# A change to a kernel

A Trainium2 kernel in raw Bass. Each change is traced through the code before it is run; then its result is given, and at the end why.

## The inputs

From the reference program:

~~~python
kernel_name = 'mk_conv_attn_hybrid_d2_conv_nhwc128_r2_903b48'
~~~

The reference program's inputs, by name, type and shape:

~~~text
x: float32 [16, 32, 32, 64]
L0_conv_gn_scale: float32 [64]
L0_conv_gn_bias: float32 [64]
L0_conv_wq: float32 [64, 64]
L0_conv_bq: float32 [64]
L0_conv_wk: float32 [64, 64]
L0_conv_bk: float32 [64]
L0_conv_wv: float32 [64, 64]
L0_conv_bv: float32 [64]
L0_conv_wo: float32 [64, 64]
L0_conv_bo: float32 [64]
L1_attn_Wq: float32 [64, 64]
L1_attn_Wk: float32 [64, 64]
L1_attn_Wv: float32 [64, 64]
L1_ffn_gate_w: float32 [32, 64]
L1_ffn_gate_b: float32 [32]
L1_ffn_weight1: float32 [32, 65, 256]
L1_ffn_weight2: float32 [32, 257, 64]
~~~

## The kernel

This version passes the check below. Parts that the changes do not touch are left out, as marked.

~~~python
from contextlib import ExitStack
import numpy as np
import concourse.bass as bass
from concourse import mybir
ALU = mybir.AluOpType
ACT = mybir.ActivationFunctionType
AX = mybir.AxisListType
F32 = mybir.dt.float32
F32R = mybir.dt.float32r
BF16 = mybir.dt.bfloat16
B, S, C = 16, 1024, 64
P = 128
NT = S // P
NJ = NT // 2
HALF = S // 2
E, HID, TOPK = 32, 256, 8
GROUP = 4
SCALE = float(C) ** -0.5
EPS_GN, EPS_LN = 1e-6, 1e-5
MASKED = -1e30
KROWS = C + NT
NEG_HUGE = -3e38
NST, NP = 3, 4
BG = 4
UNITS_1 = [(t, a, 0) for t in range(NT) for a in range(2)]
UNITS_2 = [(t, a, j0) for t in range(NT) for a, j0 in ((0, (t + 1) // 2), (1, t // 2)) if j0 < NJ]
UNITS = {1: UNITS_1, 2: UNITS_2}
PIECES_1 = [(c, h, NJ) for c in range(NT) for h in range(2)]
# ... lines 29 to 40 stand in the diff
    "p1.tr": ["tr", "xt", "bn", "ag"], "p1.g1": ["mm", "gv", "d", "d2"],
    "p1.g2": ["mm", "ve", "rstd", "a", "ma", "b"], "p1.h": ["hf", "hh", "la", "lb", "hi"],
# ... lines 43 to 54 stand in the diff
LOOP_FIRST, LOOP_TRIPS = 2, 6
LAST = B
def main_runs(ph, i):
    return i < B if ph == 1 else i >= 1
def pieces_image(ph, i):
    n = i - 1 if ph == 1 else i + 1
    return n, 0 <= n < B
class Image:
    def __init__(self, first, trip=None):
        self.first, self.trip = first, trip
        self.parity = first % 2
    def __add__(self, k):
        return Image(self.first + k, self.trip)
    @property
    def value(self):
        return self.first if self.trip is None else self.trip * 2 + self.first
def count_increments():
    counts, at = {}, {}
    def inc(sem, key, by=1):
        at[sem] = at.get(sem, 0) + by
        counts[sem, key] = at[sem]
    def side(name, n):
        for step in STEPS[name]:
            inc(CHAIN[name[:2]], (name, n, step))
# ... lines 79 to 88 left out
    for i in range(0, B + 1):
        for ph in (1, 2):
# ... lines 91 to 93 left out
            if run:
# ... lines 95 to 97 left out
                for t in range(NT):
                    inc("values_done", (ph, n, t))
                    inc("rows_added", (ph, n, t))
                inc("out_copied", (ph, n))
                if ph == 1:
                    inc("bias_added", n)
# ... lines 104 to 106 left out
                    inc("maxima_taken", (3 - ph, m, p))
            for slot in sorted(SIDES[ph]):
                for name, d in SIDES[ph][slot]:
                    if 0 <= i + d < B:
                        side(name, i + d)
            if ph == 1 and 0 <= i - 2:
# ... lines 113 to 119 stand in the diff
COUNTS = count_increments()
def done(sem, *key):
    image = next((k for k in key if isinstance(k, Image)), None)
    flat = lambda n: tuple(n if isinstance(k, Image) else k for k in key)
    at = lambda n: COUNTS[sem, flat(n) if len(key) > 1 else n]
    if image is None:
        return COUNTS[sem, key]
    first = at(image.first)
    if image.trip is None:
        return first
    step = at(image.first + 2) - first
    for k in range(LOOP_TRIPS):
        assert at(image.first + 2 * k) == first + k * step, (sem, key)
    return image.trip * step + first
def earlier(sem, *key, back=1):
    v = done(sem, *key)
    image = next((k for k in key if isinstance(k, Image)), None)
# ... lines 137 to 139 left out
def exists(sem, *key):
    flat = tuple(k.first if isinstance(k, Image) else k for k in key)
    return (sem, flat if len(flat) > 1 else flat[0]) in COUNTS
# ... lines 143 to 150 left out
        sb = lambda name, shape, dt=F32: whole.enter_context(nc.sbuf_tensor(name, shape, dt))
# ... lines 152 to 158 left out
def attention_part(nc, ctx, g):
    (x, xv, logits_dram, t2_dram, u_all, ident_f, gate_b_sb) = (
        g[k] for k in ("x", "xv", "logits_dram", "t2_dram", "u_all", "ident_f", "gate_b_sb"))
    def sb(name, shape, dt=F32):
        return ctx.enter_context(nc.sbuf_tensor(name, shape, dt))
# ... lines 164 to 167 left out
    scores = ps("scores", [P, NST, HALF])
    maxima_in = ps("maxima_in", [P, 2, HALF])
    values_out = ps("values_out", [P, HALF])
    proj_ps = ps("proj_ps", [P, HALF])
    fin_ps = ps("fin_ps", [P, HALF])
    keys = {s: [sb(f"keys{s}{q}", [P, S], F32R) for q in range(2)] for s in (1, 2)}
    keys_hi = {s: [sb(f"keys_hi{s}{q}", [KROWS, S], F32R) for q in range(2)] for s in (1, 2)}
# ... lines 175 to 177 left out
    prob_sum = {s: sb(f"prob_sum{s}", [P, S]) for s in (1, 2)}
    maxima = {s: sb(f"maxima{s}", [P, NT, 2]) for s in (1, 2)}
    neg_max = {s: sb(f"neg_max{s}", [P, NT]) for s in (1, 2)}
    x_sb = [sb(f"x_sb{q}", [P, NT, C]) for q in range(2)]
    x_bias = sb("x_bias", [P, NT, C])
    t1 = [sb(f"t1{q}", [P, NT, C]) for q in range(2)]
# ... lines 184 to 192 stand in the diff
    h_stack = sb("h_stack", [P, S], F32R)
    bn = sb("bn", [P, 6])
# ... lines 195 to 208 stand in the diff
    rows = sb("rows", [1, 2, C])
    bias_out = sb("bias_out", [P, C])
    ones_f = sb("ones_f", [P, P])
    minus_half = sb("minus_half", [P, NT])
    chan = sb("chan", [P, 4])
    bv_col = sb("bv_col", [C, 1])
# ... lines 215 to 220 left out
    names = ["x_loaded", "scores_ready", "exp_done", "values_done", "rows_added", "out_copied", "bias_added",
             "maxima_ready", "maxima_taken", "proj_step", "fin_step", "norm_step", "block_stored",
             "const_loaded", "zeroed", "const_step"]
    (x_loaded, scores_ready, exp_done, values_done, rows_added, out_copied, bias_added, maxima_ready,
     maxima_taken, proj_step, fin_step, norm_step, block_stored, const_loaded, zeroed, const_step) = [
# ... lines 226 to 271 left out
    def key_cols(t):
        c = (t % 2) * HALF + (t // 2) * P
        return slice(c, c + P)
    @block.sync
    def _(sp):
        sp.dma_start(x_sb[0][:, :, :], xv[0]).then_inc(x_loaded, 16)
        for dst, src in const_loads:
            sp.dma_start(dst, src).then_inc(const_loaded, 16)
            if dst is const_loads[0][0]:
                pass
        sp.dma_start(x_sb[1][:, :, :], xv[1]).then_inc(x_loaded, 16)
        def held(value):
            return value if isinstance(value, int) else sp.snap(value)
        def image_of(ap, at):
            return ap[at] if isinstance(at, int) else ap[bass.ds(at, 1)].squeeze(0)
        def emit(i):
            if i.first >= 2:
                store(i + (-2))
            if i.first + 2 < B:
                at = held((i + 2).value)
# ... lines 292 to 298 stand in the diff
            sp.dma_start(u_dst, u_sb[:, :, :].rearrange("p t c -> p (t c)")).then_inc(block_stored, 16)
            sp.dma_start(image_of(t2_dram, at), t2[:, :, :].rearrange("p t c -> p (t c)")).then_inc(block_stored, 16)
            sp.wait_ge(fin_step, logits_there)
            sp.dma_start(image_of(logits_dram, at), logits[0:E, :]).then_inc(block_stored, 16)
        iterations(sp, emit)
        store(Image(B - 1))
        sp.wait_ge(block_stored, 48 * B)
    @block.tensor
    def _(pe):
        def transposes(dst, src):
            for j in range(NJ):
                mm = pe.transpose(dst[:, j * P:(j + 1) * P],
                                  src[:, 2 * j:2 * j + 2, :].rearrange("p t c -> p (t c)"), ident_f[:, :])
            return mm
        def project(w, src, a):
            pe.matmul(proj_ps[:, :], w_lo[w][:, :], src[:, a * HALF:(a + 1) * HALF], start=True, stop=False)
            return pe.matmul(proj_ps[:, :], w_hi[w][:, :], src[:, a * HALF:(a + 1) * HALF], start=False, stop=True)
        def side(name, n):
            q = n.parity
            first = STEPS[name][0]
            if name[:2] in ("p1", "p2"):
                for v in earlier("proj_step", name, n, "tr" if name.endswith("tr") else "mm") if name != "p1.h" else []:
                    pe.wait_ge(proj_step, v)
                if name == "p1.tr":
                    pe.wait_ge(x_loaded, done("x_loaded", "x", n))
                    transposes(proj_ps, x_sb[q]).then_inc(proj_step, 1)
                elif name == "p1.g1":
# ... lines 326 to 337 stand in the diff
            elif name in ("f1.rs", "f2.rs"):
                s = int(name[1])
# ... lines 340 to 361 stand in the diff
                    pe.wait_ge(fin_step, v)
                pe.matmul(fin_ps[0:2 * E, :], gate_bd[:, :], ut[:, :], start=True, stop=True).then_inc(fin_step, 1)
            elif name in ("r1", "r2"):
                s = int(name[1])
                for v in earlier("fin_step", name, n, "tr"):
                    pe.wait_ge(fin_step, v)
                pe.matmul(fin_ps[C:KROWS, 0:P], neg_max[s][:, :], ident_f[:, :], start=True, stop=True).then_inc(fin_step, 1)
        def piece(s, n, p):
            c, h, w = PIECES[s][p]
            q = n.parity
            if p == 0:
                pe.wait_ge(proj_step, done("proj_step", "p1.kb" if s == 1 else "p2.qb", n, "k2"))
# ... lines 374 to 379 left out
            pe.matmul(maxima_in[:, p % 2, 0:w * P], queries[s][q][:, c * P:(c + 1) * P],
                      keys[s][q][:, h * HALF:h * HALF + w * P], start=not diagonal, stop=True,
                      skip_group_check=diagonal).then_inc(maxima_ready, 1)
        def score(s, n, u):
            t, a, j0 = UNITS[s][u]
            q = n.parity
            lo, hi = cols(UNITS[s][u])
# ... lines 387 to 398 left out
        def values(s, n, t):
            v_sb = x_sb[n.parity] if s == 1 else normed[n.parity]
            us = [u for u, unit in enumerate(UNITS[s]) if unit[0] == t]
            if t == 0:
                for v in earlier("out_copied", s, n):
                    pe.wait_ge(out_copied, v)
            pe.wait_ge(exp_done, done("exp_done", s, n, us[-1]))
            for u in us:
                _, a, j0 = UNITS[s][u]
                lo, hi = cols(UNITS[s][u])
                mm = pe.matmul(values_out[a * C:(a + 1) * C, j0 * P:HALF], v_sb[:, t, :], probs[:, t % NP, lo:hi],
                               start=t == 0, stop=t == NT - 1, skip_group_check=True)
            mm.then_inc(values_done, 1)
# ... lines 412 to 415 left out
        pe.matmul(fin_ps[:, 2 * C:2 * C + P], a_w[:, 0, :], a_w[:, 1, :], start=True, stop=True).then_inc(const_step, 1)
        pe.wait_ge(const_step, 4)
        pe.matmul(fin_ps[:, 0:C], ones_f[0:1, :], rows[:, 1, :], start=True, stop=True).then_inc(const_step, 1)
# ... lines 419 to 427 left out
        def emit(i):
            for ph in (1, 2):
                n = i if ph == 1 else i + (-1)
                before = (2, i + (-2)) if ph == 1 else (1, i)
                for u, run in slots(ph, i):
# ... lines 433 to 442 left out
                    for name, m in sides(ph, i, u):
                        side(name, m)
        iterations(pe, emit)
        values(2, Image(B - 1), NT - 1)
        for name in ("f2.rs", "f2.out", "moe.tr", "moe.lg"):
            side(name, Image(B - 1))
    @block.scalar
    def _(act):
        def round_to(dst, src, bias=0.0):
            return nc.scalar.activation(dst, src, ACT.Identity, bias=bias, scale=1.0)
        def side(name, n):
            q = n.parity
            if name == "p1.tr":
# ... lines 456 to 461 stand in the diff
            elif name in ("p1.qa", "p1.qb", "p1.ka", "p1.kb"):
                a = int(name[-1] == "b")
# ... lines 464 to 469 stand in the diff
                nc.scalar.copy(keys[2][q][0:C, 0:HALF], proj_ps[0:C, :])
                nc.scalar.copy(keys[2][q][0:C, HALF:S], proj_ps[C:P, :]).then_inc(proj_step, 1)
            elif name in ("p2.qa", "p2.qb"):
# ... lines 473 to 481 stand in the diff
            elif name == "moe.lg":
                act.wait_ge(fin_step, done("fin_step", name, n, "mm"))
                if exists("block_stored", n + (-1)):
                    act.wait_ge(block_stored, done("block_stored", n + (-1)))
                for a in range(2):
                    mm = nc.scalar.activation(
                        logits[0:E, :].rearrange("e (j a t) -> e j a t", a=2, t=P)[:, :, a, :],
                        fin_ps[a * E:(a + 1) * E, :].rearrange("e (j t) -> e j t", t=P), ACT.Identity,
                        bias=gate_b_sb[a * E:(a + 1) * E, :], scale=1.0)
                mm.then_inc(fin_step, 1)
        def exponentials(s, n, u):
            t, a, j0 = UNITS[s][u]
            lo, hi = cols(UNITS[s][u])
            if u == 0 or UNITS[s][u - 1][0] != t:
                for v in earlier("values_done", s, n, t, back=NP):
                    act.wait_ge(values_done, v)
                for v in earlier("rows_added", s, n, t, back=NP):
                    act.wait_ge(rows_added, v)
            act.wait_ge(scores_ready, done("scores_ready", s, n, u))
            nc.scalar.activation(probs[:, t % NP, lo:hi], scores[:, (u + s - 1) % NST, 0:hi - lo], ACT.Exp,
# ... lines 502 to 510 stand in the diff
        nc.scalar.copy(w_out[1][C:P, C:P], fin_ps[0:C, 0:C])
        nc.scalar.copy(w_raw["m2"][:, :], fin_ps[:, 2 * C:2 * C + P])
        nc.scalar.activation(rows[:, 1, :], fin_ps[0:1, C:2 * C], ACT.Copy).then_inc(const_step, 1)
        act.wait_ge(const_step, 5)
        nc.scalar.copy(bias_out[:, :], fin_ps[:, 0:C]).then_inc(const_step, 1)
        act.wait_ge(const_loaded, ALL_CONST)
        for slot in sorted(SIDES_1):
            for name, d in SIDES_1[slot]:
                if name[:2] == "p1":
                    side(name, Image(0))
        def emit(i):
            for ph in (1, 2):
                n = i if ph == 1 else i + (-1)
                before = (2, i + (-2)) if ph == 1 else (1, i)
                for u, run in slots(ph, i):
                    if run:
                        exponentials(ph, n, u)
                    if u == 1 and main_runs(3 - ph, i.first if ph == 2 else i.first - 1) and before[1].first >= 0:
                        copy_out(*before)
                    for name, m in sides(ph, i, u):
# ... lines 531 to 537 stand in the diff
        def side(name, n):
# ... lines 539 to 558 stand in the diff
            if t == 0:
                return
            pool.wait_ge(exp_done, done("exp_done", s, n, us[-1]))
            if t == 1:
                if exists("fin_step", f"f{s}.rs", n + (-1), "mm"):
                    pool.wait_ge(fin_step, done("fin_step", f"f{s}.rs", n + (-1), "mm"))
                lo = 0 if s == 1 else P
                if lo:
                    nc.gpsimd.tensor_tensor(total[:, 0:lo], probs[:, 0, 0:lo], ones_f[:, 0:lo], ALU.mult)
                nc.gpsimd.tensor_tensor(total[:, lo:], probs[:, 0, lo:], new[:, lo:], ALU.add).then_inc(rows_added, 2)
# ... lines 569 to 571 left out
            if len(los) == 2 and los[0][0] + HALF == los[1][0]:
                w = HALF - los[0][0]
                view = lambda ap: ap.rearrange("p (a c) -> p a c", a=2)[:, :, HALF - w:HALF]
                nc.gpsimd.tensor_tensor(view(total[:, :]), view(total[:, :]), view(new), ALU.add).then_inc(rows_added, 1)
            else:
                for lo, hi in los:
# ... lines 578 to 588 stand in the diff
        pool.wait_ge(const_step, 6)
        for slot in sorted(SIDES_1):
            for name, d in SIDES_1[slot]:
                if name[:2] == "p1":
                    side(name, Image(0))
        def emit(i):
            for ph in (1, 2):
                n = i if ph == 1 else i + (-1)
                before = (2, i + (-2)) if ph == 1 else (1, i)
                for u, run in slots(ph, i):
# ... lines 599 to 601 left out
                        add_rows(ph, n, (u - 3) // 2)
                    if run and u == len(UNITS[ph]) - 1 and u % 2 == 0:
                        add_rows(ph, n, NT - 2)
                    if ph == 1 and run and u == 12:
                        add_bias(i)
                    for name, m in sides(ph, i, u):
# ... lines 608 to 614 stand in the diff
        def side(name, n):
            q = n.parity
            def step(chain, sem_, step_name):
                for v in earlier(chain, name, n, step_name):
                    dve.wait_ge(sem_, v)
            if name == "p1.tr":
                step("proj_step", proj_step, "bn")
                V.bn_stats(bn[:, :], xt[:, :]).then_inc(proj_step, 1)
                step("proj_step", proj_step, "ag")
                V.memset(gn[:, 11:12], 0.0)
                V.bn_aggr(gn[:, 0:2], bn[:, :]).then_inc(proj_step, 1)
            elif name == "p1.g1":
                step("proj_step", proj_step, "gv")
                V.tensor_copy(gn[:, 2:4], proj_ps[:, 0:2]).then_inc(proj_step, 1)
                step("proj_step", proj_step, "d")
                V.tensor_scalar(gn[:, 4:6], gn[:, 0:2], gn[:, 2:3], None, ALU.subtract).then_inc(proj_step, 1)
                step("proj_step", proj_step, "d2")
                V.tensor_tensor(gn[:, 4:6], gn[:, 4:6], gn[:, 4:6], ALU.mult).then_inc(proj_step, 1)
            elif name == "p1.g2":
                step("proj_step", proj_step, "ve")
                V.scalar_tensor_tensor(out=gn[:, 6:7], in0=proj_ps[:, 0:1], scalar=EPS_GN, in1=gn[:, 3:4],
                                       op0=ALU.add, op1=ALU.add).then_inc(proj_step, 1)
                step("proj_step", proj_step, "a")
                V.tensor_tensor(affine[q][:, 0:1], gn[:, 7:8], chan[:, 0:1], ALU.mult).then_inc(proj_step, 1)
                step("proj_step", proj_step, "ma")
# ... lines 640 to 651 stand in the diff
            elif name in ("p1.qa", "p1.qb"):
                c = slice(HALF * (name[-1] == "b"), HALF * (name[-1] == "b") + HALF)
                step("proj_step", proj_step, "lo")
                V.scalar_tensor_tensor(out=queries_lo[1][q][0:C, c], in0=proj_ps[0:C, :], scalar=chan[0:C, 2:3],
                                       in1=queries[1][q][0:C, c], op0=ALU.add, op1=ALU.subtract).then_inc(proj_step, 1)
            elif name in ("p1.ka", "p1.kb"):
                c = slice(HALF * (name[-1] == "b"), HALF * (name[-1] == "b") + HALF)
# ... lines 659 to 666 stand in the diff
                V.tensor_tensor(keys[2][q][C:P, HALF:S], proj_ps[C:P, :], h_hi[C:P, :], ALU.subtract).then_inc(proj_step, 1)
            elif name in ("p2.qa", "p2.qb"):
                c = slice(HALF * (name[-1] == "b"), HALF * (name[-1] == "b") + HALF)
# ... lines 670 to 710 stand in the diff
                step("fin_step", fin_step, "neg")
                V.tensor_reduce(neg_max[s][:, :], maxima[s][:, :, :], AX.X, ALU.max, negate=True).then_inc(fin_step, 1)
                step("fin_step", fin_step, "row")
                V.tensor_tensor(
                    queries_lo[s][q][C:KROWS, :].rearrange("r (c t) -> r c t", t=P),
                    fin_ps[C:KROWS, 0:P].unsqueeze(1).to_broadcast([NT, NT, P]),
                    block_rows[C:KROWS, :].rearrange("r (c t) -> r c t", t=P), ALU.mult).then_inc(fin_step, 1)
        def piece(s, n, p):
            c, h, w = PIECES[s][p]
            dve.wait_ge(maxima_ready, done("maxima_ready", s, n, p))
            V.reduce_max(maxima[s][:, c, h:h + 1], maxima_in[:, p % 2, 0:w * P], AX.X).then_inc(maxima_taken, 1)
        V.memset(w_out[1][:, :], 0.0)
        V.memset(w_out[2][0:C, C:P], 0.0)
        V.memset(w_out[2][C:P, 0:C], 0.0)
# ... lines 725 to 727 left out
        for s in (1, 2):
            for q in range(2):
                V.memset(keys_hi[s][q][C:KROWS, :].bitcast(F32), 1.0)
# ... lines 731 to 736 left out
        V.tensor_tensor(rows[:, 1, :], rows[:, 1, :], rows[:, 0, :], ALU.add).then_inc(const_step, 1)
        for k in ("q1", "k1", "m2"):
            ins = V.tensor_copy(w_hi[k][:, :], w_raw[k][:, :])
        ins.then_inc(zeroed, 1)
        dve.wait_ge(zeroed, 2)
        for k in ("q1", "k1", "m2"):
            ins = V.tensor_tensor(w_lo[k][:, :], w_raw[k][:, :], w_hi[k][:, :], ALU.subtract)
        ins.then_inc(zeroed, 1)
        for slot in sorted(SIDES_1):
            for name, d in SIDES_1[slot]:
                if name[:2] == "p1":
                    side(name, Image(0))
        for p in range(len(PIECES_1)):
            piece(1, Image(0), p)
        side("r1", Image(0))
        def emit(i):
            for ph in (1, 2):
                for u, run in slots(ph, i):
                    for s, m, p in pieces(ph, i, u):
                        piece(s, m, p)
                    for name, m in sides(ph, i, u):
                        side(name, m)
        iterations(dve, emit)
        for name in ("f2.rs", "f2.out", "l2"):
            side(name, Image(B - 1))
def expert_part(nc, ctx, g):
    (outv, logits_dram, t2_dram, u_all, ident_f) = (g[k] for k in ("outv", "logits_dram", "t2_dram", "u_all", "ident_f"))
    NG = B // BG
    def sb(name, shape, dt=F32):
        return ctx.enter_context(nc.sbuf_tensor(name, shape, dt))
    def ps(name, shape):
        return ctx.enter_context(nc.psum_tensor(name, shape, F32))
    def sem(name):
        return ctx.enter_context(nc.semaphore(name))
    lg = sb("lg", [P, NG, S])
# ... lines 772 to 778 left out
    pooled = sb("pooled", [C + 1, E, B])
# ... lines 780 to 807 left out
    def _(sp):
        for k in range(NG):
            sp.dma_start(lg[:, k, :], logits_dram[k * BG:(k + 1) * BG].rearrange("b e s -> (b e) s")).then_inc(logits_loaded[k], 16)
# ... lines 811 to 825 left out
    def _(pe):
        for k in range(NG):
            pe.wait_ge(gates_ready, k + 1)
            for r in range(2):
                if 2 * k + r >= 2:
                    pe.wait_ge(turn_copied, 2 * k + r - 1)
                for t in range(4):
                    mm = pe.transpose(turn[:, r, t * P:(t + 1) * P], gates[:, k, (4 * r + t) * P:(4 * r + t + 1) * P], ident_f[:, :])
                mm.then_inc(turned, 1)
# ... lines 835 to 837 left out
            for pair in range(BG // 2):
                for t in range(NT):
                    for odd in range(2):
                        b = 2 * pair + odd
                        mm = pe.matmul(pool_ps[odd * C:(odd + 1) * C, pair, :], u_all[:, k * BG + b, t * C:(t + 1) * C],
                                       gates_t[:, k % 2, t, b * E:(b + 1) * E], start=t == 0, stop=t == NT - 1,
                                       skip_group_check=True)
            mm.then_inc(pool_ready, 1)
# ... lines 846 to 848 left out
        for e in range(E):
            for half in range(2):
                at = (e % (E // 2)) * 2 + half
                mm = pe.matmul(hidden_ps[:, e // (E // 2), at * B:(at + 1) * B], w1_sb[:, e, half * P:(half + 1) * P],
                               pooled[:, e, :], start=True, stop=True)
            if e % (E // 2) == E // 2 - 1:
                mm.then_inc(hidden_ready, 1)
        for e in range(E):
            if e % (E // 2) == 0:
                pe.wait_ge(gelu_done, e // (E // 2) + 1)
            for half in range(2):
                mm = pe.matmul(small_ps[0:C, e * B:(e + 1) * B], w2_sb[:, e, half, :], hidden[:, e, half, :],
                               start=half == 0, stop=half == 1)
        mm.then_inc(out_ready, 1)
        pe.wait_ge(out_biased, 1)
        for k in range(NG):
            mm = pe.transpose(turn[:, 0, k * C:(k + 1) * C],
                              gathered[:, k, :, :].rearrange("c b e -> c (b e)"), ident_f[0:C, 0:C])
        mm.then_inc(image_turned, 1)
        pe.wait_ge(image_copied, 1)
        for k in range(NG):
            for r in range(NT // 2):
# ... lines 871 to 873 left out
                for t in range(2):
                    mm = pe.matmul(add_ps[:, n % 2, t * BG * C:(t + 1) * BG * C], gates[:, k, (2 * r + t) * P:(2 * r + t + 1) * P],
                                   by_image[:, k, :, :].rearrange("p b c -> p (b c)"), start=True, stop=True)
                mm.then_inc(sum_ready, 1)
    def copies(act, k):
        for r in range(2):
# ... lines 880 to 882 left out
            nc.scalar.copy(gates_t[:, k % 2, 4 * r:4 * r + 4, :].rearrange("p t g -> p (t g)"), turn[:, r, :]).then_inc(turn_copied, 1)
        act.wait_ge(pool_ready, k + 1)
        for odd in range(2):
            for pair in range(BG // 2):
                b = k * BG + 2 * pair + odd
                ins = nc.scalar.copy(pooled[0:C, :, b:b + 1].rearrange("c e o -> c (e o)"), pool_ps[odd * C:(odd + 1) * C, pair, :])
        ins.then_inc(pool_copied, 1)
# ... lines 890 to 905 left out
    def _(dve):
        V = nc.vector
        V.memset(pooled[C:C + 1, :, :], 1.0)
        V.memset(by_image[:, :, :, :], 0.0).then_inc(ones_set, 1)
        for k in range(NG):
            dve.wait_ge(logits_loaded[k], 16)
            V.max(top[:, k, :], lg[:, k, :]).then_inc(topk_step, 1)
            dve.wait_ge(topk_step, 5 * k + 1)
            V.tensor_scalar(stat[:, k, 0:1], top[:, k, 0:1], -1.0, None, ALU.mult).then_inc(topk_step, 1)
            V.match_replace(rest[:, :], top[:, k, :], lg[:, k, :], NEG_HUGE).then_inc(topk_step, 1)
            dve.wait_ge(topk_step, 5 * k + 3)
            V.tensor_tensor(chosen[:, :], lg[:, k, :], rest[:, :], ALU.not_equal).then_inc(topk_step, 1)
            dve.wait_ge(exp_ready, k + 1)
            V.reciprocal(stat[:, k, 2:3], stat[:, k, 1:2]).then_inc(topk_step, 1)
            dve.wait_ge(topk_step, 5 * k + 5)
            V.scalar_tensor_tensor(out=gates[:, k, :], in0=ex[:, k % 2, :], scalar=stat[:, k, 2:3], in1=chosen[:, :],
                                   op0=ALU.mult, op1=ALU.mult).then_inc(gates_ready, 1)
        dve.wait_ge(out_ready, 1)
        dve.wait_ge(weights_loaded, 64)
        V.tensor_tensor(gathered[:, :, :, :].rearrange("c k b e -> c e (k b)"), small_ps[0:C, :].rearrange("c (e b) -> c e b", b=B),
                        b2_sb[:, :].unsqueeze(2).to_broadcast([C, E, B]), ALU.add).then_inc(out_biased, 1)
        dve.wait_ge(image_turned, 1)
        for b in range(BG):
            r = slice(b * E, (b + 1) * E)
            ins = V.tensor_copy(by_image[r, :, b, :], turn[r, 0, 0:NG * C].rearrange("p (k c) -> p k c", c=C))
        ins.then_inc(image_copied, 1)
        for k in range(NG):
# ... lines 933 to 935 left out
            for r in range(NT // 2):
                n = k * (NT // 2) + r
                dve.wait_ge(sum_ready, n + 1)
                V.tensor_tensor(out_sb[:, k % 2, :, 2 * r:2 * r + 2, :].rearrange("p b t c -> p t b c"),
                                add_ps[:, n % 2, :].rearrange("p (t b c) -> p t b c", t=2, b=BG),
                                t2_sb[:, k % 2, :, 2 * r:2 * r + 2, :].rearrange("p b t c -> p t b c"), ALU.add).then_inc(sum_taken, 1)
# ... lines 942 to 974 left out
~~~

## The check

Each version is built for the chip and then run in the instruction-level simulator with its race detector on. The run must end, and the outputs must be finite and agree with the reference within bounds. A version can fail by a data race, a semaphore race, a deadlock, NaN or inf, wrong values, a read of memory that it has not written, or a refusal by the build. The simulator fills memory that was never written with NaN and refuses most reads of bytes that still belong to an earlier tile. The race detector takes semaphore waits and drains, with what follows from them, as order. Queue order serves between TensorE's matmuls and transposes, except in the row-tile case below; on another engine it does not order a compute instruction's write after an earlier compute instruction's read, whatever the distance. It also counts as data races, when nothing orders them, two engines on one PSUM bank and 32-partition quadrant, reads included; two matmuls from different row tiles of one tiling mode into one bank and quadrant; and two Pool instructions in which different Q7 cores both read or both write the same 16 partitions, the cores being counted from each operand's start partition. A wait on an engine's compute instruction covers its earlier compute instructions. Most reads of SBUF or PSUM bytes last written under another tensor's name are refused, padding included.

## Change 1, to the kernel above

~~~diff
--- before.py
+++ after.py
@@ -29,12 +29,12 @@
 PIECES_2 = [(c, h, w) for c in range(NT)
             for h, w in ((0, (2 * (c % NJ) + c // NJ) // 2 + 1), (1, (2 * (c % NJ) + c // NJ + 1) // 2)) if w]
 PIECES = {1: PIECES_1, 2: PIECES_2}
-SIDES_1 = {0: [("p1.tr", 1)], 2: [("p1.g1", 1)], 3: [("f2.rs", -2)], 4: [("p1.g2", 1)],
-           5: [("p1.h", 1)], 6: [("f2.out", -2), ("l2", -2)], 8: [("p1.qa", 1)], 9: [("p1.qb", 1)],
+SIDES_1 = {0: [("p1.tr", 1)], 2: [("p1.g1", 1), ("f2.rs", -2)], 3: [("p1.g2", 1)], 4: [("f2.out", -2)],
+           5: [("p1.w", 1), ("l2a", -2)], 6: [("p1.h", 1), ("l2b", -2)], 8: [("p1.qa", 1)], 9: [("p1.qb", 1)],
            10: [("p1.ka", 1)], 11: [("moe.tr", -2)], 12: [("p1.kb", 1)], 13: [("moe.lg", -2)],
            15: [("r2", -1)]}
-SIDES_2 = {3: [("f1.rs", 0)], 6: [("f1.out", 0), ("l1", 0)], 10: [("p2.tr", 0)],
-           12: [("p2.qa", 0)], 14: [("p2.qb", 0), ("r1", 1)]}
+SIDES_2 = {2: [("f1.rs", 0)], 3: [("f1.out", 0)], 5: [("l1a", 0)], 6: [("l1b", 0)], 9: [("p2.tr", 0)],
+           11: [("p2.qa", 0)], 12: [("p2.qb", 0)], 14: [("r1", 1)]}
 SIDES = {1: SIDES_1, 2: SIDES_2}
 PIECE_SLOTS = {1: [p * 13 // 16 for p in range(len(PIECES_2))], 2: [p * 13 // 16 for p in range(len(PIECES_1))]}
 STEPS = {
@@ -43,12 +43,13 @@
     "p1.qa": ["mm", "hi", "lo"], "p1.qb": ["mm", "hi", "lo"], "p1.ka": ["mm", "hi", "lo"],
     "p1.kb": ["mm", "hi", "lo", "k2"],
     "p2.tr": ["tr", "hh", "hi", "lo"], "p2.qa": ["mm", "hi", "lo"], "p2.qb": ["mm", "hi", "lo", "k2"],
-    "f1.rs": ["mm", "ri", "on", "aff"], "f1.out": ["mm", "t"],
-    "f2.rs": ["mm", "ri", "on"], "f2.out": ["mm", "t"],
+    "p1.w": ["mm", "ws", "bb"],
+    "f1.rs": ["mm", "tr", "ri"], "f1.out": ["mm", "sc", "t"],
+    "f2.rs": ["mm", "tr", "ri"], "f2.out": ["mm", "sc", "t"],
     "moe.tr": ["tr", "ut"], "moe.lg": ["mm", "lg"],
     "r1": ["neg", "tr", "row"], "r2": ["neg", "tr", "row"],
-    "l1": ["sum", "nm", "xc", "sq", "vs", "ve", "rs", "v"],
-    "l2": ["sum", "nm", "xc", "sq", "vs", "ve", "rs", "v"],
+    "l1a": ["bn", "ag", "ve", "rs"], "l1b": ["nm", "v"],
+    "l2a": ["bn", "ag", "ve", "rs"], "l2b": ["nm", "v"],
 }
 CHAIN = {"p1": "proj_step", "p2": "proj_step", "f1": "fin_step", "f2": "fin_step", "mo": "fin_step",
          "r1": "fin_step", "r2": "fin_step", "l1": "norm_step", "l2": "norm_step"}
@@ -113,7 +114,7 @@
                 inc("block_stored", i - 2, 48)
             if ph == 1 and i + 2 < B:
                 inc("x_loaded", ("x", i + 2), 16)
-    for name in ("f2.rs", "f2.out", "l2", "moe.tr", "moe.lg"):
+    for name in ("f2.rs", "f2.out", "l2a", "l2b", "moe.tr", "moe.lg"):
         side(name, B - 1)
     inc("block_stored", B - 1, 48)
     return counts
@@ -184,9 +185,9 @@
     t2 = sb("t2", [P, NT, C])
     normed = [sb(f"normed{q}", [P, NT, C]) for q in range(2)]
     u_sb = sb("u_sb", [P, NT, C])
-    centred = sb("centred", [P, NT, C])
-    squares = sb("squares", [P, NT, C])
-    ln = sb("ln", [P, 6, NT])
+    ln_bn = sb("ln_bn", [P, NT, 6])
+    ln_mv = sb("ln_mv", [P, NT, 2])
+    ln = sb("ln", [P, 3, NT])
     xt = sb("xt", [P, HALF])
     h_full = sb("h_full", [P, HALF])
     h_hi = sb("h_hi", [P, HALF], F32R)
@@ -195,14 +196,16 @@
     gn = sb("gn", [P, 12])
     affine = [sb(f"affine{q}", [P, 2]) for q in range(2)]
     out_raw = sb("out_raw", [P, HALF])
-    recip = sb("recip", [P, HALF])
-    out_norm = sb("out_norm", [P, HALF])
+    row_sum = sb("row_sum", [P, NT, 32])
+    recip = sb("recip", [P, NT])
     ut = sb("ut", [P, HALF])
     logits = sb("logits", [2 * E, S])
     w_raw = {k: sb(f"w_raw_{k}", [P, P]) for k in ("q1", "k1", "m2")}
     w_hi = {k: sb(f"w_hi_{k}", [P, P], F32R) for k in ("q1", "k1", "m2")}
     w_lo = {k: sb(f"w_lo_{k}", [P, P], F32R) for k in ("q1", "k1", "m2")}
     w_out = {s: sb(f"w_out{s}", [P, P]) for s in (1, 2)}
+    w_scaled = [sb(f"w_scaled{q}", [P, P]) for q in range(2)]
+    bias_full = [sb(f"bias_full{q}", [P, C]) for q in range(2)]
     gate_bd = sb("gate_bd", [P, 2 * E])
     a_w = sb("a_w", [C, 2, P])
     vo = sb("vo", [C, 3, C])
@@ -292,7 +295,7 @@
                 sp.wait_ge(fin_step, done("fin_step", "f1.out", i, "t"))
                 sp.dma_start(x_sb[i.parity][:, :, :], image_of(xv, at)).then_inc(x_loaded, 16)
         def store(n):
-            at, normed_u, logits_there = (held(n.value), held(done("norm_step", "l2", n, "v")),
+            at, normed_u, logits_there = (held(n.value), held(done("norm_step", "l2b", n, "v")),
                                           held(done("fin_step", "moe.lg", n, "lg")))
             sp.wait_ge(norm_step, normed_u)
             u_dst = u_all[:, n.value, :] if n.trip is None else u_all[:, bass.ds(at, 1), :].squeeze(1)
@@ -326,12 +329,15 @@
                     pe.matmul(proj_ps[:, 0:2], group_mean[:, :], gn[:, 0:2], start=True, stop=True).then_inc(proj_step, 1)
                 elif name == "p1.g2":
                     pe.matmul(proj_ps[:, 0:2], group_mean[:, :], gn[:, 4:6], start=True, stop=True).then_inc(proj_step, 1)
+                elif name == "p1.w":
+                    pe.matmul(proj_ps[:, 0:C], affine[q][0:C, 1:2].to_broadcast([C, P]), w_out[1][0:C, 0:C],
+                              start=True, stop=True).then_inc(proj_step, 1)
                 elif name in ("p1.qa", "p1.qb"):
                     project("q1", h_stack, int(name == "p1.qb")).then_inc(proj_step, 1)
                 elif name in ("p1.ka", "p1.kb"):
                     project("k1", h_stack, int(name == "p1.kb")).then_inc(proj_step, 1)
                 elif name == "p2.tr":
-                    pe.wait_ge(norm_step, done("norm_step", "l1", n, "v"))
+                    pe.wait_ge(norm_step, done("norm_step", "l1b", n, "v"))
                     transposes(proj_ps, normed[q]).then_inc(proj_step, 1)
                 elif name in ("p2.qa", "p2.qb"):
                     project("m2", keys[2][q], int(name == "p2.qb")).then_inc(proj_step, 1)
@@ -340,22 +346,27 @@
                 for v in earlier("fin_step", name, n, "mm"):
                     pe.wait_ge(fin_step, v)
                 pe.wait_ge(rows_added, done("rows_added", s, n, NT - 1))
-                for a in range(2):
-                    mm = pe.matmul(fin_ps[a * C:(a + 1) * C, :], ones_f[:, 0:C], prob_sum[s][:, a * HALF:(a + 1) * HALF],
+                for r in range(4):
+                    mm = pe.matmul(fin_ps[r * 32:(r + 1) * 32, 0:NT * 32], ones_f[:, 0:32],
+                                   prob_sum[s][:, :].rearrange("p (k q) -> p k q", q=P)[:, :, r * 32:(r + 1) * 32],
                                    start=True, stop=True)
                 mm.then_inc(fin_step, 1)
             elif name in ("f1.out", "f2.out"):
                 s = int(name[1])
                 for v in earlier("fin_step", name, n, "mm"):
                     pe.wait_ge(fin_step, v)
+                pe.wait_ge(out_copied, done("out_copied", s, n))
+                if s == 1:
+                    pe.wait_ge(proj_step, done("proj_step", "p1.w", n, "ws"))
+                weights = w_scaled[q] if s == 1 else w_out[2]
                 for j in range(NJ):
-                    mm = pe.matmul(fin_ps[:, j * P:(j + 1) * P], out_norm[:, j * P:(j + 1) * P], w_out[s][:, :],
+                    mm = pe.matmul(fin_ps[:, j * P:(j + 1) * P], out_raw[:, j * P:(j + 1) * P], weights[:, :],
                                    start=True, stop=True)
                 mm.then_inc(fin_step, 1)
             elif name == "moe.tr":
                 for v in earlier("fin_step", name, n, "tr"):
                     pe.wait_ge(fin_step, v)
-                pe.wait_ge(norm_step, done("norm_step", "l2", n, "v"))
+                pe.wait_ge(norm_step, done("norm_step", "l2b", n, "v"))
                 transposes(fin_ps, u_sb).then_inc(fin_step, 1)
             elif name == "moe.lg":
                 for v in earlier("fin_step", name, n, "mm"):
@@ -456,6 +467,8 @@
                 act.wait_ge(proj_step, done("proj_step", name, n, "tr"))
                 nc.scalar.copy(xt[:, :], proj_ps[:, :]).then_inc(proj_step, 1)
             elif name == "p1.h":
+                act.wait_ge(proj_step, done("proj_step", name, n, "hf"))
+                nc.scalar.copy(h_hi[:, :], h_full[:, :]).then_inc(proj_step, 1)
                 act.wait_ge(proj_step, done("proj_step", name, n, "lb"))
                 nc.scalar.copy(h_stack[0:C, 0:HALF], h_hi[0:C, :])
                 nc.scalar.copy(h_stack[0:C, HALF:S], h_hi[C:P, :]).then_inc(proj_step, 1)
@@ -464,6 +477,9 @@
                 act.wait_ge(proj_step, done("proj_step", name, n, "mm"))
                 dst, b = (queries[1][q], 2) if name[3] == "q" else (keys[1][q], 3)
                 round_to(dst[:, a * HALF:(a + 1) * HALF], proj_ps[:, :], chan[:, b:b + 1]).then_inc(proj_step, 1)
+                if name == "p1.kb":
+                    act.wait_ge(proj_step, done("proj_step", name, n, "lo"))
+                    nc.scalar.copy(keys_hi[1][q][0:C, :], keys[1][q][0:C, :]).then_inc(proj_step, 1)
             elif name == "p2.tr":
                 act.wait_ge(proj_step, done("proj_step", name, n, "tr"))
                 nc.scalar.copy(h_hi[:, :], proj_ps[:, :]).then_inc(proj_step, 1)
@@ -473,9 +489,20 @@
                 a = int(name[-1] == "b")
                 act.wait_ge(proj_step, done("proj_step", name, n, "mm"))
                 nc.scalar.copy(queries[2][q][:, a * HALF:(a + 1) * HALF], proj_ps[:, :]).then_inc(proj_step, 1)
-            elif name in ("l1", "l2"):
-                act.wait_ge(norm_step, done("norm_step", name, n, "xc"))
-                nc.scalar.activation(squares[:, :, :], centred[:, :, :], ACT.Square).then_inc(norm_step, 1)
+                if name == "p2.qb":
+                    act.wait_ge(proj_step, done("proj_step", name, n, "lo"))
+                    nc.scalar.copy(keys_hi[2][q][0:C, :], keys[2][q][0:C, :]).then_inc(proj_step, 1)
+            elif name in ("l1b", "l2b"):
+                src, dst = (t1[q], normed[q]) if name == "l1b" else (t2, u_sb)
+                if name == "l1b" and exists("values_done", 2, n + (-2), NT - 1):
+                    act.wait_ge(values_done, done("values_done", 2, n + (-2), NT - 1))
+                if name == "l2b" and exists("block_stored", n + (-1)):
+                    act.wait_ge(block_stored, done("block_stored", n + (-1)))
+                act.wait_ge(norm_step, done("norm_step", name, n, "nm"))
+                for t in range(NT):
+                    ins = nc.scalar.activation(dst[:, t, :], src[:, t, :], ACT.Identity, bias=ln[:, 2, t:t + 1],
+                                               scale=ln[:, 1, t:t + 1])
+                ins.then_inc(norm_step, 1)
             elif name == "moe.tr":
                 act.wait_ge(fin_step, done("fin_step", name, n, "tr"))
                 nc.scalar.copy(ut[:, :], fin_ps[:, :]).then_inc(fin_step, 1)
@@ -502,9 +529,9 @@
                                  scale=SCALE).then_inc(exp_done, 1)
         def copy_out(s, n):
             act.wait_ge(values_done, done("values_done", s, n, NT - 1))
-            other = ("f2.rs", n + (-2)) if s == 1 else ("f1.rs", n + 1)
-            if exists("fin_step", other[0], other[1], "on"):
-                act.wait_ge(fin_step, done("fin_step", other[0], other[1], "on"))
+            other = ("f2.out", n + (-2)) if s == 1 else ("f1.out", n + 1)
+            if exists("fin_step", other[0], other[1], "mm"):
+                act.wait_ge(fin_step, done("fin_step", other[0], other[1], "mm"))
             nc.scalar.copy(out_raw[:, :], values_out[:, :]).then_inc(out_copied, 1)
         act.wait_ge(const_step, 2)
         nc.scalar.copy(w_out[1][0:C, 0:C], fin_ps[0:C, 0:C])
@@ -531,7 +558,7 @@
                         side(name, m)
         iterations(act, emit)
         copy_out(2, Image(B - 1))
-        for name in ("f2.rs", "f2.out", "l2", "moe.tr", "moe.lg"):
+        for name in ("f2.rs", "f2.out", "l2a", "l2b", "moe.tr", "moe.lg"):
             side(name, Image(B - 1))
     @block.gpsimd
     def _(pool):
@@ -539,20 +566,9 @@
             if name == "p1.g2":
                 pool.wait_ge(proj_step, done("proj_step", name, n, "ve"))
                 nc.gpsimd.tensor_tensor(gn[:, 7:8], gn[:, 6:7], minus_half[:, 0:1], ALU.pow).then_inc(proj_step, 1)
-            elif name in ("l1", "l2"):
-                src, dst = (t1[n.parity], normed[n.parity]) if name == "l1" else (t2, u_sb)
-                pool.wait_ge(norm_step, done("norm_step", name, n, "nm"))
-                nc.gpsimd.tensor_tensor(centred[:, :, :], src[:, :, :], ln[:, 1, :].unsqueeze(2).to_broadcast([P, NT, C]),
-                                        ALU.add).then_inc(norm_step, 1)
+            elif name in ("l1a", "l2a"):
                 pool.wait_ge(norm_step, done("norm_step", name, n, "ve"))
-                nc.gpsimd.tensor_tensor(ln[:, 4, :], ln[:, 3, :], minus_half[:, :], ALU.pow).then_inc(norm_step, 1)
-                pool.wait_ge(norm_step, done("norm_step", name, n, "rs"))
-                if name == "l1" and exists("values_done", 2, n + (-2), NT - 1):
-                    pool.wait_ge(values_done, done("values_done", 2, n + (-2), NT - 1))
-                if name == "l2" and exists("block_stored", n + (-1)):
-                    pool.wait_ge(block_stored, done("block_stored", n + (-1)))
-                nc.gpsimd.tensor_tensor(dst[:, :, :], centred[:, :, :], ln[:, 4, :].unsqueeze(2).to_broadcast([P, NT, C]),
-                                        ALU.mult).then_inc(norm_step, 1)
+                nc.gpsimd.tensor_tensor(ln[:, 1, :], ln[:, 0, :], minus_half[:, :], ALU.pow).then_inc(norm_step, 1)
         def add_rows(s, n, t):
             us = [u for u, unit in enumerate(UNITS[s]) if unit[0] == t]
             total, new = prob_sum[s], probs[:, t % NP, :]
@@ -578,11 +594,11 @@
                     ins = nc.gpsimd.tensor_tensor(total[:, lo:hi], total[:, lo:hi], new[:, lo:hi], ALU.add)
                 ins.then_inc(rows_added, 1)
         def add_bias(n):
-            pool.wait_ge(x_loaded, done("x_loaded", "x", n))
+            pool.wait_ge(proj_step, done("proj_step", "p1.w", n, "bb"))
             if exists("fin_step", "f1.out", n + (-1), "t"):
                 pool.wait_ge(fin_step, done("fin_step", "f1.out", n + (-1), "t"))
             nc.gpsimd.tensor_tensor(x_bias[:, :, :], x_sb[n.parity][:, :, :],
-                                    bias_out[:, :].unsqueeze(1).to_broadcast([P, NT, C]), ALU.add).then_inc(bias_added, 1)
+                                    bias_full[n.parity][:, :].unsqueeze(1).to_broadcast([P, NT, C]), ALU.add).then_inc(bias_added, 1)
         nc.gpsimd.memset(minus_half[:, :], -0.5)
         nc.gpsimd.memset(ones_f[:, :], 1.0).then_inc(zeroed, 1)
         pool.wait_ge(zeroed, 1)
@@ -608,7 +624,7 @@
                         side(name, m)
         iterations(pool, emit)
         add_rows(2, Image(B - 1), NT - 1)
-        side("l2", Image(B - 1))
+        side("l2a", Image(B - 1))
     @block.vector
     def _(dve):
         V = nc.vector
@@ -640,12 +656,16 @@
                 V.tensor_tensor(gn[:, 8:9], gn[:, 2:3], affine[q][:, 0:1], ALU.mult).then_inc(proj_step, 1)
                 step("proj_step", proj_step, "b")
                 V.tensor_tensor(affine[q][:, 1:2], chan[:, 1:2], gn[:, 8:9], ALU.subtract).then_inc(proj_step, 1)
+            elif name == "p1.w":
+                step("proj_step", proj_step, "ws")
+                V.tensor_scalar(w_scaled[q][:, :], w_out[1][:, :], affine[q][:, 0:1], None, ALU.mult).then_inc(proj_step, 1)
+                if exists("bias_added", n + (-2)):
+                    dve.wait_ge(bias_added, done("bias_added", n + (-2)))
+                V.tensor_tensor(bias_full[q][:, :], proj_ps[:, 0:C], bias_out[:, :], ALU.add).then_inc(proj_step, 1)
             elif name == "p1.h":
                 step("proj_step", proj_step, "hf")
                 V.tensor_scalar(h_full[:, :], xt[:, :], affine[q][:, 0:1], affine[q][:, 1:2], ALU.mult,
                                 ALU.add).then_inc(proj_step, 1)
-                step("proj_step", proj_step, "hh")
-                V.tensor_copy(h_hi[:, :], h_full[:, :]).then_inc(proj_step, 1)
                 step("proj_step", proj_step, "la")
                 V.tensor_tensor(h_stack[C:P, 0:HALF], h_full[0:C, :], h_hi[0:C, :], ALU.subtract).then_inc(proj_step, 1)
                 V.tensor_tensor(h_stack[C:P, HALF:S], h_full[C:P, :], h_hi[C:P, :], ALU.subtract).then_inc(proj_step, 1)
@@ -659,8 +679,6 @@
                 step("proj_step", proj_step, "lo")
                 V.scalar_tensor_tensor(out=keys[1][q][C:P, c], in0=proj_ps[C:P, :], scalar=chan[C:P, 3:4],
                                        in1=keys[1][q][C:P, c], op0=ALU.add, op1=ALU.subtract).then_inc(proj_step, 1)
-                if name == "p1.kb":
-                    V.tensor_copy(keys_hi[1][q][0:C, :], keys[1][q][0:C, :]).then_inc(proj_step, 1)
             elif name == "p2.tr":
                 step("proj_step", proj_step, "lo")
                 V.tensor_tensor(keys[2][q][C:P, 0:HALF], proj_ps[0:C, :], h_hi[0:C, :], ALU.subtract)
@@ -670,41 +688,42 @@
                 step("proj_step", proj_step, "lo")
                 V.tensor_tensor(queries_lo[2][q][0:C, c], proj_ps[0:C, :], queries[2][q][0:C, c],
                                 ALU.subtract).then_inc(proj_step, 1)
-                if name == "p2.qb":
-                    V.tensor_copy(keys_hi[2][q][0:C, :], keys[2][q][0:C, :]).then_inc(proj_step, 1)
             elif name in ("f1.rs", "f2.rs"):
                 s = int(name[1])
+                step("fin_step", fin_step, "tr")
+                V.transpose(row_sum[:, :, :].rearrange("p k q -> p (k q)"), fin_ps[:, 0:NT * 32]).then_inc(fin_step, 1)
                 step("fin_step", fin_step, "ri")
-                V.reciprocal(recip[:, :], fin_ps[:, :]).then_inc(fin_step, 1)
-                dve.wait_ge(out_copied, done("out_copied", s, n))
-                step("fin_step", fin_step, "on")
-                V.tensor_tensor(out_norm[:, :], out_raw[:, :], recip[:, :], ALU.mult).then_inc(fin_step, 1)
-                if s == 1:
-                    step("fin_step", fin_step, "aff")
-                    V.tensor_scalar(out_norm[:, :], out_norm[:, :], affine[q][:, 0:1], affine[q][:, 1:2], ALU.mult,
-                                    ALU.add).then_inc(fin_step, 1)
-            elif name == "f1.out":
+                V.reciprocal(recip[:, :].rearrange("p (j a) -> p a j", a=2),
+                             row_sum[:, :, 0].rearrange("p (a j) -> p a j", a=2)).then_inc(fin_step, 1)
+            elif name in ("f1.out", "f2.out"):
+                if name == "f2.out" and exists("block_stored", n + (-1)):
+                    dve.wait_ge(block_stored, done("block_stored", n + (-1)))
+                step("fin_step", fin_step, "sc")
+                dst, base = (t1[q], x_bias) if name == "f1.out" else (t2, t1[q])
+                V.tensor_tensor(dst[:, :, :], fin_ps[:, :].rearrange("p (t c) -> p t c", c=C),
+                                recip[:, :].unsqueeze(2).to_broadcast([P, NT, C]), ALU.mult).then_inc(fin_step, 1)
+                if name == "f1.out":
+                    dve.wait_ge(bias_added, done("bias_added", n))
                 step("fin_step", fin_step, "t")
-                dve.wait_ge(bias_added, done("bias_added", n))
-                V.tensor_tensor(t1[q][:, :, :].rearrange("p t c -> p (t c)"), fin_ps[:, :],
-                                x_bias[:, :, :].rearrange("p t c -> p (t c)"), ALU.add).then_inc(fin_step, 1)
-            elif name == "f2.out":
-                step("fin_step", fin_step, "t")
-                if exists("block_stored", n + (-1)):
-                    dve.wait_ge(block_stored, done("block_stored", n + (-1)))
-                V.tensor_tensor(t2[:, :, :].rearrange("p t c -> p (t c)"), fin_ps[:, :],
-                                t1[q][:, :, :].rearrange("p t c -> p (t c)"), ALU.add).then_inc(fin_step, 1)
-            elif name in ("l1", "l2"):
-                src = t1[q] if name == "l1" else t2
+                V.tensor_tensor(dst[:, :, :], dst[:, :, :], base[:, :, :], ALU.add).then_inc(fin_step, 1)
+            elif name in ("l1a", "l2a"):
+                src = t1[q] if name == "l1a" else t2
                 dve.wait_ge(fin_step, done("fin_step", f"f{name[1]}.out", n, "t"))
-                step("norm_step", norm_step, "sum")
-                V.reduce_sum(ln[:, 0, :], src[:, :, :], AX.X).then_inc(norm_step, 1)
+                step("norm_step", norm_step, "bn")
+                for t in range(NT):
+                    ins = V.bn_stats(ln_bn[:, t, :], src[:, t, :])
+                ins.then_inc(norm_step, 1)
+                step("norm_step", norm_step, "ag")
+                V.memset(ln[:, 2, :], 0.0)
+                for t in range(NT):
+                    ins = V.bn_aggr(ln_mv[:, t, :], ln_bn[:, t, :])
+                ins.then_inc(norm_step, 1)
+                step("norm_step", norm_step, "ve")
+                V.tensor_scalar(ln[:, 0, :], ln_mv[:, :, 1], EPS_LN, None, ALU.add).then_inc(norm_step, 1)
+            elif name in ("l1b", "l2b"):
                 step("norm_step", norm_step, "nm")
-                V.tensor_scalar(ln[:, 1, :], ln[:, 0, :], -1.0 / C, None, ALU.mult).then_inc(norm_step, 1)
-                step("norm_step", norm_step, "vs")
-                V.reduce_sum(ln[:, 2, :], squares[:, :, :], AX.X).then_inc(norm_step, 1)
-                step("norm_step", norm_step, "ve")
-                V.tensor_scalar(ln[:, 3, :], ln[:, 2, :], 1.0 / C, EPS_LN, ALU.mult, ALU.add).then_inc(norm_step, 1)
+                V.scalar_tensor_tensor(out=ln[:, 2, :], in0=ln_mv[:, :, 0], scalar=-1.0, in1=ln[:, 1, :],
+                                       op0=ALU.mult, op1=ALU.mult).then_inc(norm_step, 1)
             elif name in ("r1", "r2"):
                 s = int(name[1])
                 dve.wait_ge(maxima_taken, done("maxima_taken", s, n, len(PIECES[s]) - 1))
~~~

### Trace

Step 1, hunks in order.
- SIDES/STEPS: `l1`, `l2` become `l1a`, `l1b`, `l2a`, `l2b`; `p1.w` is added; the slots and the steps of `f1.*` and `f2.*` change.
- `count_increments`: the tail lists `"f2.rs", "f2.out", "l2a", "l2b", "moe.tr", "moe.lg"`.
- Buffers: `centred`, `squares`, `out_norm` go. `ln_bn`, `ln_mv`, `row_sum`, `w_scaled`, `bias_full` come; `recip` becomes [P, NT] and `ln` becomes [P, 3, NT].
- SP `store`: waits for `l2b` "v".
- PE: a `p1.w` matmul into `proj_ps`; row sums in four 32-row blocks; `f*.out` takes `out_raw` and scaled weights; `moe.tr` waits for `l2b`.
- ACT: takes the `h_hi` and `keys_hi` copies and the final normalisation; `copy_out` waits for `f*.out` "mm"; its tail is `l2a`, `l2b`.
- Pool: only the pow remains in `l1a`/`l2a`; `add_bias` uses `bias_full`; its tail is `side("l2a", Image(B - 1))`.
- DVE: `p1.w`, the transpose and reciprocal, `sc` and `t`, bn statistics, `nm`.

Step 2, row sums. For r the PE writes `fin_ps[r * 32:(r + 1) * 32, 0:NT * 32]`, 8 × 32 = 256 fp32 columns, 1 KiB of one bank. K is 128, so there is no row tile split, and the four outputs lie in four quadrants, so one `start=True` does not clear another's bits. Does the transpose put the right sum on the right partition? Before it, row 32r+j, column 32k+i holds the sum for column 128k+32r+i. A 32×32 block transpose puts it at partition 32r+i, `[k, j]`. The reciprocal takes `row_sum[:, :, 0]`, k = 4a+j, and stores it at 2j+a. `out_raw` has a in the partition half and j in the column block, so the projected token tile is t = 2j+a. The index agrees. The DVE's 32×32 transpose is the block form the Trainium skill's VectorE page describes.

Step 3, order on `fin_ps` and `recip`. "tr" waits for "mm", "ri" follows "tr", and `f*.out` on the PE waits for its preceding chain entry, "ri". So the transpose has read the bank before the PE overwrites it. "sc" waits for that matmul and reads `recip`; the next `f*.rs` comes a phase later in the chain. In phase 1 the chain order is `f2.rs` (slot 2), `f2.out` (4), `moe.tr` (11), `moe.lg` (13), with no interleaving. "sc" writes `dst` and "t" reads it after `step("fin_step", fin_step, "t")`, so the same-engine read-after-write has its wait.

Step 4, `out_raw`. `copy_out(1, n)` in phase 2 overwrites what `f2.out` of n−2 read, and that sits at phase 1 slot 4 of the same trip. `act.wait_ge(fin_step, done("fin_step", other[0], other[1], "mm"))` covers it. For s = 2, n = i−2, it waits for `f1.out` of i−1, emitted in the previous trip. PE's new `out_copied` wait covers the read.

Step 5, `p1.w`. The matmul takes `affine[q][0:C, 1:2]` after "b"; K = 64 and `w_out[1][0:C, 0:C]` share start partition 0. Is `bias_out` written before the DVE's first read in the prologue? ACT copies it before its `p1.tr` copy of `xt`, and the DVE waits on that copy's `proj_step` before `bn_stats`; a wait on an ACT instruction covers its earlier ones. `w_out[1]` is covered the same way. `w_scaled[q]` from two images back was read by `f1.out`, whose "mm" the DVE awaited before "sc". `bias_full[q]` is guarded by `dve.wait_ge(bias_added, done("bias_added", n + (-2)))`. Pool's dropped `x_loaded` wait follows from "bb", since PE's `p1.tr` awaited the load earlier in that chain.

Step 6, moved copies. ACT's `h_hi` copy waits for "hf", and "la" on the DVE waits for "hh". The `keys_hi` copies wait for "lo" and signal "k2", which `piece` awaits. `h_full` and `h_hi` are not rewritten before that chain moves on.

Step 7, layer norm within the loop. DVE "bn", "ag", "ve"; Pool "rs"; DVE "nm"; ACT "v". The memset of `ln[:, 2, :]` comes after the preceding "v" through the chain, and "nm" writes the same bytes after waiting for "rs". ACT reads `ln[:, 1, :]` after "nm", hence after "rs". `normed` is guarded by `values_done` of n−2, `u_sb` by `block_stored` of n−1. Slots 4, 5, 6 for image i−2 in phase 1 keep emission order equal to count order.

Step 8, the tails, engine by engine, for image B−1 = 15. The loop handles `l2a` at offset −2 in phase 1; i runs to 16, so the last image handled inside is 14, and 15 is left to the tails.
- Count: `l2a` gives bn, ag, ve, rs; `l2b` gives nm, v, all on `norm_step`.
- ACT: `"l2a", "l2b"` are present, and `l2b` waits for "nm".
- Pool: `side("l2a", Image(B - 1))` waits for "ve".
- DVE: the printed last lines of its block are `for name in ("f2.rs", "f2.out", "l2"):` and `side(name, Image(B - 1))`. Does any hunk alter them? The DVE hunks end at the `neg` step's neighbourhood; none reaches the tail.

Step 9, what `side("l2", ...)` does on the DVE now. The branches are `("l1a", "l2a")` and `("l1b", "l2b")`, then `("r1", "r2")`. The string "l2" equals none of them. Before the chain there is only `q = n.parity` and the definition of `step`, so no table is looked up and no error is raised. The call emits nothing. Hence for image 15 no `bn_stats`, `bn_aggr`, variance or `nm` instruction exists.

Step 10, consequence with values. Let N be the `norm_step` count after image 15's `l1b` and all earlier steps. The counts give bn = N+1, ag = N+2, ve = N+3, rs = N+4, nm = N+5, v = N+6. The DVE emits no increment past N. Pool waits for N+3 before its pow; nobody raises it. ACT waits for N+5. PE's `moe.tr` waits for `l2b` "v", N+6, and so does SP in `store(Image(B - 1))`. SP's final `sp.wait_ge(block_stored, 48 * B)` also stays unmet. Could another engine supply the missing increments? Only "rs" is Pool's and "v" is ACT's, and both sit behind these waits. Four engines wait for ever.

Step 11, anything met earlier? The steps above closed the new accesses within the loop. The zero-step stationary operand `to_broadcast([C, P])` steps one row in dim 0 and zero along the partition, which fits the SBUF page's rule that partitions come from dim 0. Some PE lines between 419 and 442 are left out and cannot be judged. The space change is mostly a saving: `out_norm`, `centred`, `squares` go.

Step 12, weighing. The stuck tail is certain on every schedule: the DVE's unedited `"l2"` names no branch, so `norm_step` stops at N while Pool, ACT, PE and SP wait above it. No race or value fault was found ahead of it. The forecast is a deadlock after the loop, on image 15.

Verdict before the run: it deadlocks (chance of passing: 3 in 100).

### Result

The version deadlocked.

~~~text
DeadlockException: Deadlock detected!
simulate(): machine quiescent with 27 timeline(s) still parked — deadlock:
  core 0 I-190: parked on SemWait { wait: SyncWait { sync_type: semaphore, id: 111, ant_name: Some("norm_step"), wait_mode: sem_ge_imm, wait_value: Some(192), wait_reg: None }, receive_overhead_ns: 0 }
  core 0 I-2258: parked on SemWait { wait: SyncWait { sync_type: semaphore, id: 111, ant_name: Some("norm_step"), wait_mode: sem_ge_imm, wait_value: Some(192), wait_reg: None }, receive_overhead_ns: 29 }
  core 0 I-3444: parked on SemWait { wait: SyncWait { sync_type: semaphore, id: 111, ant_name: Some("norm_step"), wait_mode: sem_ge_imm, wait_value: Some(191), wait_reg: None }, receive_overhead_ns: 8 }
[cut]
~~~

## Trying a fix

Steps 8 to 10 found it. At 12 increments per image, `norm_step` stops at N = 186: value 191 is the last image's "nm", 192 its "v". DVE's stale tail name "l2" supplies neither; other parked timelines are cut. The tail must name `l2a`, then `l2b`.

~~~diff
--- before.py
+++ after.py
@@ -777,5 +777,5 @@
                         side(name, m)
         iterations(dve, emit)
-        for name in ("f2.rs", "f2.out", "l2"):
+        for name in ("f2.rs", "f2.out", "l2a", "l2b"):
             side(name, Image(B - 1))
 def expert_part(nc, ctx, g):
~~~

DVE now emits "bn", "ag" and "ve" as 187 to 189; Pool adds 190, DVE "nm" 191 and ACT "v" 192, so PE and SP can go on. The order matches `count_increments`, and no buffer grows. The remaining risk is a race or wrong value that the deadlock hid, since the expert part and the output comparison were not reached; the printed orders and index maps agree, so a pass is likely. Chance of passing: 88 in 100.

The patched version passed the check.

The passing run confirms that the tail name was the whole fault and that no race or wrong value lay behind it in the simulator; the patched version was not run on a chip. The patch cures the fault: the missing DVE instructions are now emitted, no wait is loosened, and nothing of the change is given up. The printed tails of Pool, ACT and PE show no further place to mend.

## Why change 1 failed

The deciding rule comes from the code: `count_increments` fixes what each wait through `done` or `earlier` asks for, so every counted increment that such a wait's value includes needs an engine that emits it. Before the change the DVE's `side` still had the branch `("l1", "l2")`, which protected the tail line. A chip would hang too (not run), since the Trainium skill's page "Debugging Trainium Hangs" names unsatisfiable semaphore waits as a cause.

The trace in hindsight. The forecast was right, and by the real cause. Steps 8 and 9 decided it and hold: the tails of ACT, Pool and DVE were read against the new names, and "l2" was found to match no DVE branch. Step 10's count of what then stays unmet holds as well.

Step 1 is wrong in a detail: only `f1.out` takes scaled weights, while `f2.out` takes `w_out[2]`. Step 3's phase 1 order leaves out `r2` at slot 15. Step 4's "previous trip" is the previous iteration of `i`: a trip of the loop takes two images, so it can be the same trip. Step 9's last sentence holds for the second layer norm alone, since image 15's `l1a` and `l1b` do emit such instructions. Step 10's N has to be read as the count before the tail, since image 14's `l2b` is counted after image 15's `l1b`.

The patched version passing settles in the simulator the doubts closed in steps 2 to 7: the row-sum transpose, `out_raw`, `p1.w`, the moved copies and the loop's normalisation order. It also settles there the broadcast stationary operand of step 11. Step 11 says that left-out PE lines could not be judged; the finding did not rest on them.

To carry over. When a step is renamed or split in a kernel whose engines dispatch on name strings, check every call list, prologue and tail of each engine against the new branches. A name that matches none can silently drop increments still counted elsewhere.
